# A change to a kernel

A Trainium2 kernel in raw Bass. Each change is traced through the code before it is run; then its result is given, and at the end why.

## The inputs

From the reference program:

~~~python
kernel_name = 'mk_decoder_postln_d1_seqx_r4_bf3e67'
~~~

The reference program's inputs, by name, type and shape:

~~~text
x: float32 [32, 256, 256]
fside_BxSxS_0: float32 [32, 256, 256]
ctx_1024: float32 [32, 77, 256]
mask_Bx16xSxS_bk1: bool [32, 16, 256, 256]
L0_attn_Wqkv: float32 [768, 256]
L0_attn_Wproj: float32 [256, 256]
L0_attn_bproj: float32 [256]
L0_xattn_Wq: float32 [1024, 256]
L0_xattn_bq: float32 [1024]
L0_xattn_Wk: float32 [1024, 256]
L0_xattn_bk: float32 [1024]
L0_xattn_Wgk: float32 [1024, 256]
L0_xattn_bgk: float32 [1024]
L0_xattn_Wv: float32 [1024, 256]
L0_xattn_bv: float32 [1024]
L0_xattn_Wgv: float32 [1024, 256]
L0_xattn_bgv: float32 [1024]
L0_xattn_Wo: float32 [256, 1024]
L0_xattn_bo: float32 [256]
L0_ffn_gate_weight: float32 [8, 256]
L0_ffn_ln_gamma: float32 [256]
L0_ffn_ln_beta: float32 [256]
L0_ffn_wi: float32 [8, 256, 1024]
L0_ffn_wo: float32 [8, 1024, 256]
L0_ffn_conf_w1: float32 [128, 256]
L0_ffn_conf_b1: float32 [128]
L0_ffn_conf_w2: float32 [1, 128]
L0_ffn_conf_b2: float32 [1]
L0_ffn_comp_w: float32 [1, 256]
L0_ffn_comp_b: float32 [1]
~~~

## The kernel

This version passes the check below. Parts that the changes do not touch are left out, as marked.

~~~python
from contextlib import ExitStack
from dataclasses import dataclass
import concourse.bass as bass
from concourse import mybir
ALU = mybir.AluOpType
ACT = mybir.ActivationFunctionType
AX = mybir.AxisListType
F32 = mybir.dt.float32
BF16 = mybir.dt.bfloat16
U8 = mybir.dt.uint8
F32R = mybir.dt.float32r
I32 = mybir.dt.int32
U32 = mybir.dt.uint32
P = 128
B, S, C = 32, 256, 256
TT = S // P
KC = C // P
LD = 16
HP = P // LD
# ... lines 20 to 24 left out
KT_TILES = (P, P, G)
PW = 3 * P
STEPS = XH * TT
E, I = 8, 1024
# ... lines 29 to 35 stand in the diff
SCALE = DK ** -0.5
NL = LD * HP + HP
RING = 2
OUTS = 4
VOUTS = 2
# ... lines 41 to 47 stand in the diff
    wproj: object
    wq: object
# ... lines 50 to 64 left out
def wait(eng, sem, value):
    if not isinstance(value, int) or value > 0:
        eng.wait_ge(sem, value)
def stand(eng, sem):
    eng.sem_inc(sem, 1)
def chain(eng, sem, b, per_batch):
    done = [0]
    def link(ins):
        done[0] += 1
        assert done[0] <= per_batch
        ins.then_inc(sem, 1)
        eng.wait_ge(sem, b * per_batch + done[0])
    return link, done
def decoder_kernel(nc, io):
# ... lines 79 to 93 stand in the diff
            def split(name, shape):
                return sb(name + "_hi", shape, F32R), sb(name + "_lo", shape, F32R)
            def sems(name, n):
                return [w.enter_context(nc.semaphore(f"{name}{i}")) for i in range(n)]
            weights = Weights(
                wqkv=split("wqkv", [P, KC, 3 * C]), wproj=sb("wproj", [P, KC, C]), wq=split("wq", [P, KC, XF]),
                wk=split("wk", [P, KC, XF]), wv=split("wv", [P, KC, XF]), wo=split("wo", [P, PAIRS, C]),
                wgate=sb("wgate", [P, KC, E]), col_bias=sb("col_bias", [P, 3, PAIRS]),
# ... lines 102 to 111 stand in the diff
            return ctx.enter_context(nc.sbuf_tensor(name, shape, dt))
        def split(name, shape):
            return sb(name + "_hi", shape, F32R), sb(name + "_lo", shape, F32R)
        def sem(name):
            return ctx.enter_context(nc.semaphore(name))
# ... lines 117 to 136 left out
        block = ctx.enter_context(nc.Block())
# ... lines 138 to 246 left out
            def store(n):
                g, j = divmod(n, PAIRS)
                c0, size = GROUPS[g]
                act.wait_ge(gk_ready, n + 1)
                act.dma_start(gk_dram[j][:, c0:c0 + size], weights.gk_out[:, n % OUTS, 0:size]
                              ).then_inc(weights.gk_stored[n % OUTS], 16)
# ... lines 253 to 300 left out
        def _(pool):
            for g, (c0, size) in enumerate(GROUPS):
                pool.wait_ge(ctx_loaded[g % 2], 16 * KC * (g // 2 + 1))
                if g >= 2:
                    pool.wait_ge(gk_full, PAIRS * (g - 1))
                    pool.wait_ge(gv_full, PAIRS // 2 * (g - 1))
                stand(pool, p_stood)
                src = ctx_in[:, g % 2, :, 0:size]
                hi, lo = (h[:, :, 0:size] for h in ctx_t[g % 2])
# ... lines 310 to 316 stand in the diff
        def split(name, shape):
            return sb(name + "_hi", shape, F32R), sb(name + "_lo", shape, F32R)
        def sem(name):
            return ctx.enter_context(nc.semaphore(name))
        def bank(name):
            return ctx.enter_context(nc.psum_tensor(name, [P, 512], F32))
        ident = consts[:, 0:P]
        before = consts[:, P:2 * P]
# ... lines 325 to 328 left out
        wgate, col_bias, row_bias = weights.wgate, weights.col_bias, weights.row_bias
# ... lines 330 to 360 left out
        prob_t = sb("prob_t", [P, 2, 3, S])
        o_t = split("o_t", [P, S])
        z2 = z
        stats = sb("stats", [P, TT, 6])
# ... lines 365 to 377 stand in the diff
        top_f = sb("top_f", [P, TT])
        rel = sb("rel", [P, TT, E])
        e_rel = sb("e_rel", [P, TT, E])
        e_sum = sb("e_sum", [P, TT])
        p_top = sb("p_top", [P, TT])
        onehot = sb("onehot", [P, TT, E])
# ... lines 384 to 390 stand in the diff
        score = [bank(f"score{i}") for i in range(4)]
# ... lines 392 to 397 left out
        mask_loaded = [sem(f"mask_loaded{i}") for i in range(2)]
# ... lines 399 to 405 stand in the diff
        exp_ready, feature_ready, lin_kv_ready = sem("exp_ready"), sem("feature_ready"), sem("lin_kv_ready")
# ... lines 407 to 417 left out
        out_full, o_rounded, o_ready = sem("out_full"), sem("o_rounded"), sem("o_ready")
        o_proj_full, o_proj_free = sem("o_proj_full"), sem("o_proj_free")
        var_ready, rstd_ready, x2_ready = sem("var_ready"), sem("rstd_ready"), sem("x2_ready")
        r_var_ready, r_rstd_ready = sem("r_var_ready"), sem("r_rstd_ready")
        normed_ready, affine_half, tok_ready = sem("normed_ready"), sem("affine_half"), sem("tok_ready")
        tok_t_full, tok_t_ready = sem("tok_t_full"), sem("tok_t_ready")
# ... lines 424 to 430 stand in the diff
        ZEROED = E * CAP // (P * TT)
        def flat(t):
            return t[:, :, :].rearrange("p a b -> p (a b)")
        def plain(t):
            return t.bitcast(F32)
        def periods(eng, period, first=1):
# ... lines 437 to 443 left out
        def _(sp):
# ... lines 445 to 448 left out
            def load_x(b):
                wait(sp, z_ready, b)
                stand(sp, sp_stood)
                sp.dma_start(x_in[:, :, :], batch_of(io["x"], b)).then_inc(x_loaded, 16)
            def load_f_t(b):
                wait(sp, f_split, b)
                stand(sp, sp_stood)
                sp.dma_start(f_t_in[:, :, :], batch_of(io["f_t"], b)[:, :, 0:S]).then_inc(f_t_loaded, 16)
            def load_mask(b, u):
                wait(sp, mask_ready, PAIRS * b + 2 * u - 2)
                stand(sp, sp_stood)
                n = STEPS // 4
# ... lines 461 to 469 stand in the diff
                sp.dma_start(k_s[:, j % RING, S:NK], gk_dram[j][:, bass.ds(b * G, G)]).then_inc(gk_loaded[j % RING], 16)
            def load_grid_values(b, i):
                wait(sp, out_full, PAIRS * b - (0 if i else PAIRS // 2))
                stand(sp, sp_stood)
                cols = slice(i * 512, i * 512 + 512)
                sp.dma_start(v_s[0:G, 2, cols], gv_dram[bass.ds(b * G, G), cols]).then_inc(gv_loaded[i], 16)
            def period(p):
                attend, front, route = parts(p)
# ... lines 478 to 482 left out
                if attend:
                    load_mask(p, 2)
                    load_grid_keys(p, 2)
                    load_grid_values(p, 1)
# ... lines 487 to 495 stand in the diff
                if attend:
# ... lines 497 to 502 stand in the diff
                    load_mask(p + 1, 1)
# ... lines 504 to 512 stand in the diff
            for i in range(OUTS):
                sp.wait_ge(weights.gk_stored[i], 16 * len(range(i, n_gk, OUTS)))
            for i in range(VOUTS):
                sp.wait_ge(weights.gv_stored[i], 16 * len(range(i, n_gv, VOUTS)))
            load_x(0)
# ... lines 518 to 524 stand in the diff
            def multiply(out, lhs, rhs, tiles, first=True, last=True, **how):
# ... lines 526 to 530 left out
                for k in range(tiles):
                    for i, (x, y) in enumerate(terms):
                        at = k * len(terms) + i
# ... lines 534 to 539 left out
            def transposed(ps, src):
                blocks = [(k, t) for k in range(KC) for t in range(TT)]
                for n, (k, t) in enumerate(blocks):
                    mm = pe.transpose(ps[:, n * P:n * P + P], src[:, t, k * P:k * P + P], ident)
                return mm
            def clear(p, j, k):
                attend, front, route = parts(p)
# ... lines 547 to 635 left out
            def others(p, j):
# ... lines 637 to 645 left out
                if j == 2 and front:
# ... lines 647 to 649 left out
                    ps = fill(p, j, 3)
# ... lines 651 to 656 left out
                if j == 3:
                    if front:
                        pe.wait_ge(feature_ready, 4 * n + 4)
                        pe.wait_ge(lin_kv_ready, n + 1)
                        for t in range(TT):
                            ps = fill(p, j, 1 + t)
# ... lines 663 to 666 left out
                if j == 4:
                    if attend:
                        values(p, 3, fill(p, j, 2))
                    if front:
                        ps = fill(p, j, 1)
                        pe.wait_ge(lin_a_ready, TT * n + TT)
                        transposed(ps, lin_a).then_inc(lin_t_full, 1)
# ... lines 674 to 680 stand in the diff
                        pe.wait_ge(lin_at_ready, n + 1)
                        for t in range(TT):
                            mm = multiply(ps[:, t * C:t * C + C], lin_at[:, :, t * P:t * P + P], wproj, KC)
                        mm.then_inc(lin_proj_full, 1)
                    if route:
                        ps = fill(p, j, 2)
# ... lines 687 to 690 left out
                if j == 6 and front:
                    pe.wait_ge(f_split, n + 1)
                    values(n, 0, fill(p, j, 2))
                    ps = fill(p, j, 1)
                    pe.wait_ge(x1_ready, n + 1)
                    transposed(ps, x1).then_inc(x1_t_full, 1)
                if j == 7:
                    if route:
                        ps = fill(p, j, 3)
# ... lines 700 to 704 left out
            def period(p):
                attend, front, route = parts(p)
# ... lines 707 to 742 left out
        def _(act):
# ... lines 744 to 836 left out
            act.wait_ge(pool_zeros, 2)
# ... lines 838 to 840 left out
        def _(dve):
            def moments(src, st, m, var, link, ready):
                for t in range(TT):
                    last = dve.bn_stats(st[:, t, :], src[:, t, :])
                link(last)
                stand(dve, dve_stood)
# ... lines 847 to 853 stand in the diff
                                             ALU.subtract, ALU.mult)
                last.then_inc(ready, 1)
            def mask_scores(p, j, m):
                s = STEPS * p + 4 * j + m
                c = column(4 * j + m)
                wait(dve, prob_ready, s - 3)
# ... lines 860 to 886 left out
            def query_features(n, link):
# ... lines 888 to 890 left out
                for k in range(KC):
                    last = dve.tensor_tensor(lin_kv[:, k, :], score[3][:, k * NL:k * NL + NL], own_head, ALU.mult)
                last.then_inc(lin_kv_ready, 1)
            def linear_out(n, link):
                for t in range(TT):
                    ps = score[1 + t]
# ... lines 897 to 900 left out
                    for k in range(KC):
                        last = dve.tensor_tensor(
# ... lines 903 to 913 left out
            def linear_norm(n):
                dve.wait_ge(l_rstd_ready, n + 1)
                wait(dve, x1_bias_ready, n)
# ... lines 917 to 921 left out
            def residual(r, link):
                dve.wait_ge(x1_bias_ready, r + 1)
                dve.wait_ge(o_proj_full, r + 1)
                dve.tensor_tensor(z2[:, :, :], o_proj[:, :].rearrange("p (t c) -> p t c", t=TT), x1_bias[:, :, :],
                                  ALU.add).then_inc(o_proj_free, 1)
# ... lines 927 to 942 stand in the diff
                                ).then_inc(logit_ready, 1)
                dve.wait_ge(logit_ready, r + 1)
                stand(dve, dve_stood)
# ... lines 946 to 948 left out
                dve.tensor_tensor(rel[:, :, :], logit[:, :, :], top[:, :, 0:1].to_broadcast([P, TT, E]),
                                  ALU.subtract).then_inc(rel_ready, 1)
            def choice(r, link):
# ... lines 952 to 955 left out
                link(dve.tensor_tensor(onehot[:, :, :], expert_no.unsqueeze(1).to_broadcast([P, TT, E]),
                                       top_f[:, :].unsqueeze(2).to_broadcast([P, TT, E]), ALU.is_equal))
                dve.tensor_tensor(seen[:, 1, :], seen[:, 0, :], onehot[:, 0, :], ALU.add).then_inc(seen_ready, 1)
            def top_weight(r, link):
# ... lines 960 to 965 stand in the diff
                                  onehot[:, :, :], ALU.mult).then_inc(own_rank_ready, 1)
# ... lines 967 to 981 stand in the diff
                    link, done = chain(dve, dve_chain, p + 1, CHAIN)
                if route:
                    rlink, rdone = chain(dve, dve_router_chain, p - 1, ROUTER_CHAIN)
                for j in range(PAIRS):
# ... lines 986 to 1030 left out
                    if j == 7 and attend and not route:
                        dve.sem_inc(own_rank_ready, 1)
# ... lines 1033 to 1044 stand in the diff
                    pool.wait_ge(mask_loaded[u % 2], 16 * (2 * b + u // 2 + 1))
                wait(pool, masked_ready, STEPS * b + 4 * (j - RING) + 4)
                stand(pool, pool_stood)
                slot, half_at = j % RING * 4, j % 2 * 4
                pool.tensor_scalar(mask_add[:, slot:slot + 4, 0:S], mask_in[:, u % 2, half_at:half_at + 4, :], MASKED,
                                   1.0, ALU.mult, ALU.mult).then_inc(mask_ready, 1)
            def split_in(b, src, halves, half_done, ready):
                pool.tensor_copy(halves[0][:, :, :], src).then_inc(half_done, 1)
# ... lines 1053 to 1065 left out
            def weigh(p, j, m):
# ... lines 1067 to 1069 left out
                pool.tensor_scalar(prob[:, m, 0:NK], prob[:, m, 0:NK], inv_total[:, c:c + 1], None,
                                   ALU.mult).then_inc(pool_weighted, 1)
            def add_rows(dst, src, n, ready):
                for t in range(TT):
                    last = pool.tensor_tensor(dst[:, t, :], src[:, t, :], row_bias[:, n, :], ALU.add)
                last.then_inc(ready, 1)
            def affine(r):
# ... lines 1077 to 1083 stand in the diff
                last.then_inc(tok_ready, 1)
            def scatter(r):
                pool.wait_ge(scatter_ready, r + 1)
                pool.wait_ge(tok_ready, r + 1)
                stand(pool, pool_stood)
# ... lines 1089 to 1095 stand in the diff
                n = p + 1
                for j in range(PAIRS):
# ... lines 1098 to 1114 left out
                    if j == 2:
                        if attend:
                            pool.wait_ge(x1_ready, p + 1)
                            wait(pool, o_proj_free, p)
# ... lines 1119 to 1127 stand in the diff
                        split_f(n)
# ... lines 1129 to 1135 stand in the diff
            pool.memset(lin_v[:, :, :, P:NL], 1.0).then_inc(pool_zeros, 1)
            pool.wait_ge(pool_zeros, 2)
            periods(pool, period)
            pool.wait_ge(scattered, 32 * B)
# ... lines 1140 to 1150 left out
    return slice(i * DK, i * DK + DK)
def is_zero(b):
# ... lines 1153 to 1159 stand in the diff
        def split(name, shape):
            return sb(name + "_hi", shape, F32R), sb(name + "_lo", shape, F32R)
        def sem(name):
            return ctx.enter_context(nc.semaphore(name))
        def flat(t):
            return t[:, :, :].rearrange("p a b -> p (a b)")
# ... lines 1166 to 1178 stand in the diff
        slots_loaded = [sem("slots_loaded0"), sem("slots_loaded1")]
        wi_loaded = [sem("wi_loaded0"), sem("wi_loaded1")]
        wo_loaded = [sem("wo_loaded0"), sem("wo_loaded1")]
        weight_rounded, weight_split = sem("weight_rounded"), sem("weight_split")
        t_full, slots_rounded, slots_split = sem("t_full"), sem("slots_rounded"), sem("slots_split")
# ... lines 1184 to 1192 stand in the diff
            src, halves = (wi_in[i], wi[i]) if n < PIECES // 2 else (wo_in[i], wo[i])
            cols = slice(n % (PIECES // 2) * PIECE, (n % (PIECES // 2) + 1) * PIECE)
            return [flat(t)[:, cols] for t in (src,) + halves]
        block = ctx.enter_context(nc.Block())
        def all_experts(eng, expert):
            for i in range(2):
                expert(0, i, False)
            with eng.Fori(1, E // 2 - 1) as g:
                for i in range(2):
                    expert(g, i, False)
            for i in range(2):
                expert(E // 2 - 1, i, i == 1)
        def following(g, i):
            return (g, 1) if i == 0 else (g + 1, 0)
        @block.sync
# ... lines 1208 to 1236 stand in the diff
                terms = [(lhs[0], rhs[0]), (lhs[0], rhs[1]), (lhs[1], rhs[0])]
# ... lines 1238 to 1240 left out
            def transposes(g, i):
                pe.wait_ge(slots_loaded[i], 16 * g + 16)
                for k in range(KC):
                    for t in range(ST):
                        mm = pe.transpose(ps_t[k][:, t * P:t * P + P], slots_in[i][:, t, k * P:k * P + P], ident)
                    mm.then_inc(t_full, 1)
            def expert(g, i, last):
                e = 2 * g + i
                pe.wait_ge(slots_split, KC * e + KC)
                pe.wait_ge(weight_split, PIECES * e + PIECES // 2)
                for f in range(IT):
                    wait(pe, gelu_ready, IT * e + f - 1)
                    for k in range(KC):
                        mm = products(ps_h[f % 2][:, :], [w[:, k, f * P:f * P + P] for w in wi[i]],
                                      [x[:, k, :] for x in slots_t], k == 0, k == KC - 1)
                    mm.then_inc(h_full, 1)
                if not last:
                    transposes(*following(g, i))
                pe.wait_ge(weight_split, PIECES * e + PIECES)
                for v in range(ST // 2):
                    wait(pe, o_ready, 2 * e + v - 1)
                    for u in (2 * v, 2 * v + 1):
                        for f in range(IT):
                            if u == 0:
                                pe.wait_ge(hidden_split, IT * e + f + 1)
                            mm = products(ps_o[v][:, (u % 2) * C:(u % 2) * C + C],
                                          [h[:, f, u * P:u * P + P] for h in hidden],
                                          [w[:, f, :] for w in wo[i]], f == 0, f == IT - 1)
                    mm.then_inc(o_full, 1)
# ... lines 1270 to 1272 left out
        def _(act):
            def weight(g, i, n):
                if n % (PIECES // 2) == 0:
                    act.wait_ge(wo_loaded[i] if n else wi_loaded[i], 16 * g + 16)
                src, hi, lo = piece(i, n)
                act.activation(hi, src, ACT.Copy).then_inc(weight_rounded, 1)
            def slots(g, i):
                for k in range(KC):
                    act.wait_ge(t_full, KC * (2 * g + i) + k + 1)
                    act.activation(slots_t[0][:, k, :], ps_t[k][:, :], ACT.Copy).then_inc(slots_rounded, 1)
            def expert(g, i, last):
                e = 2 * g + i
                for f in range(IT):
                    wait(act, hidden_split, IT * e + f - 1)
                    act.wait_ge(h_full, IT * e + f + 1)
                    act.activation(gelu[:, f % 2, :], ps_h[f % 2][:, :], ACT.Gelu).then_inc(gelu_ready, 1)
                    act.wait_ge(gelu_ready, IT * e + f + 1)
                    act.activation(hidden[0][:, f, :], gelu[:, f % 2, :], ACT.Copy).then_inc(hidden_rounded, 1)
                if not last:
                    slots(*following(g, i))
                    for n in range(PIECES):
                        weight(*following(g, i), n)
            slots(0, 0)
            for n in range(PIECES):
                weight(0, 0, n)
            all_experts(act, expert)
        @block.vector
        def _(dve):
            def plain(t):
                return t.bitcast(F32)
            def weight(g, i, n):
                dve.wait_ge(weight_rounded, PIECES * (2 * g + i) + n + 1)
                src, hi, lo = piece(i, n)
                dve.tensor_tensor(lo, src, plain(hi), ALU.subtract).then_inc(weight_split, 1)
            def slots(g, i):
                for k in range(KC):
# ... lines 1309 to 1468 stand in the diff
    def channels_first(w):
        return w.T.reshape(-1, P, w.shape[0]).transpose(1, 0, 2)
# ... lines 1471 to 1475 left out
    consts = np.concatenate([
        np.eye(P), np.triu(np.ones((P, P)), 1), np.ones((P, P)),
        head[:, None] == head[None], head[:, None] == np.arange(HP)[None],
        np.broadcast_to(np.arange(E)[None], (P, E))], axis=1).astype(np.float32)
# ... lines 1480 to 1509 left out
    io = {name: nc.dram_tensor("in_" + name, a.shape, mybir.dt.from_np(a.dtype), kind="ExternalInput").ap()
          for name, a in arrays.items()}
# ... lines 1512 to 1516 left out
~~~

## The check

Each version is built for the chip and then run in the instruction-level simulator with its race detector on. The run must end, and the outputs must be finite and agree with the reference within bounds. A version can fail by a data race, a semaphore race, a deadlock, NaN or inf, wrong values, a read of memory that it has not written, or a refusal by the build. The simulator fills memory that was never written with NaN and refuses most reads of bytes that still belong to an earlier tile.

## Change 1, to the kernel above

~~~diff
--- before.py
+++ after.py
@@ -29,7 +29,8 @@
 CAP = 512
 ST = CAP // P
 IT = I // P
-TILES = B * TT
+ROW = 2 * C + 2
+BEYOND = 1e5
 EPS_LIN = 1e-6
 EPS_LN = 1e-5
 MASKED = -1e30
@@ -41,7 +42,7 @@
 GROUP = 6 * G
 GROUPS = [(c, min(GROUP, B * G - c)) for c in range(0, B * G, GROUP)]
 CHAIN = 10
-ROUTER_CHAIN = 17
+ROUTER_CHAIN = 16
 @dataclass
 class Weights:
     wqkv: object
@@ -79,15 +80,11 @@
     with ExitStack() as keep:
         def dram(name, shape):
             return nc.dram_tensor(name, shape, F32, kind="Internal").ap()
-        x2_dram = dram("x2_dram", [B, P, TT, C])
-        slots_dram = dram("slots_dram", [E * CAP, C])
-        rows_dram = dram("rows_dram", [E * CAP, C])
-        consts = keep.enter_context(nc.sbuf_tensor("consts", [P, 3 * P + NL + E], F32))
-        weight = keep.enter_context(nc.sbuf_tensor("weight", [P, TILES], F32))
-        gather_at = keep.enter_context(nc.sbuf_tensor("gather_at", [P, TILES], I32))
-        half_pow = keep.enter_context(nc.sbuf_tensor("half_pow", [P, TT], F32))
+        slots_dram = dram("slots_dram", [E * CAP, ROW])
         gk_dram = dram("gk_dram", [PAIRS, P, B * G])
         gv_dram = dram("gv_dram", [B * G, XF])
+        consts = keep.enter_context(nc.sbuf_tensor("consts", [P, 3 * P + NL + E], F32))
+        half_pow = keep.enter_context(nc.sbuf_tensor("half_pow", [P, 2 * TT], F32))
         with ExitStack() as w:
             def sb(name, shape, dt=F32):
                 return w.enter_context(nc.sbuf_tensor(name, shape, dt))
@@ -102,10 +99,8 @@
                 row_bias=sb("row_bias", [P, 4, C]), gk_out=sb("gk_out", [P, OUTS, GROUP]),
                 gv_out=sb("gv_out", [P, VOUTS, XF]), gk_stored=sems("gk_stored", OUTS), gv_stored=sems("gv_stored", VOUTS))
             prepare(nc, io, consts, weights, gk_dram, gv_dram)
-            attention_and_router(nc, io, consts, weights, weight, gather_at, half_pow, x2_dram, slots_dram, gk_dram,
-                                 gv_dram)
-        experts(nc, io, consts, slots_dram, rows_dram)
-        combine(nc, io, weight, gather_at, half_pow, x2_dram, rows_dram)
+            attention_and_router(nc, io, consts, weights, half_pow, slots_dram, gk_dram, gv_dram)
+        experts(nc, io, consts, half_pow, slots_dram)
 def prepare(nc, io, consts, weights, gk_dram, gv_dram):
     with ExitStack() as ctx:
         def sb(name, shape, dt=F32):
@@ -310,7 +305,7 @@
                 pool.tensor_copy(hi, src).then_inc(ctx_rounded, 1)
                 pool.wait_ge(ctx_rounded, g + 1)
                 pool.tensor_tensor(lo, src, hi.bitcast(F32), ALU.subtract).then_inc(ctx_split, 1)
-def attention_and_router(nc, io, consts, weights, weight, gather_at, half_pow, x2_dram, slots_dram, gk_dram, gv_dram):
+def attention_and_router(nc, io, consts, weights, half_pow, slots_dram, gk_dram, gv_dram):
     with ExitStack() as ctx:
         def sb(name, shape, dt=F32):
             return ctx.enter_context(nc.sbuf_tensor(name, shape, dt))
@@ -365,13 +360,16 @@
         mv = sb("mv", [P, TT, 2])
         var_eps = sb("var_eps", [P, TT])
         rstd = sb("rstd", [P, TT])
-        x2 = sb("x2", [P, TT, C])
-        tok = sb("tok", [P, TT, C])
+        row = sb("row", [P, TT, ROW])
+        tok, x2, row_weight, row_token = row[:, :, 0:C], row[:, :, C:2 * C], row[:, :, 2 * C], row[:, :, 2 * C + 1]
+        base = sb("base", [P, TT, C])
+        token = sb("token", [P, TT])
+        above = sb("above", [P, 1])
         tok_t = sb("tok_t", [P, KC, S])
         r_stats = sb("r_stats", [P, TT, 6])
         r_mv = sb("r_mv", [P, TT, 2])
-        r_var = sb("r_var", [P, TT])
-        r_rstd = sb("r_rstd", [P, TT])
+        r_var = sb("r_var", [P, 2, TT])
+        r_rstd = sb("r_rstd", [P, 2, TT])
         logit = sb("logit", [P, TT, E])
         top = sb("top", [P, TT, 8])
         top_at = sb("top_at", [P, TT, 8], U32)
@@ -384,7 +382,6 @@
         seen = sb("seen", [P, TT, E])
         own_rank = sb("own_rank", [P, TT, E])
         rank = sb("rank", [P, TT])
-        kept_rank = sb("kept_rank", [P, TT])
         beyond = sb("beyond", [P, TT])
         slot_f = sb("slot_f", [P, TT])
         scatter_at = sb("scatter_at", [P, TT], I32)
@@ -399,7 +396,7 @@
         x_split, f_split, f_rounded = sem("x_split"), sem("f_split"), sem("f_rounded")
         x_rounded = sem("x_rounded")
         slots_zeroed, scattered = sem("slots_zeroed"), sem("scattered")
-        x2_stored, x2_free = sem("x2_stored"), sem("x2_free")
+        base_ready, base_stored, rows_free = sem("base_ready"), sem("base_stored"), sem("rows_free")
         pool_zeros, dve_zeros = sem("pool_zeros"), sem("dve_zeros")
         lin_kv_full, lin_q_full, lin_sum_full = sem("lin_kv_full"), sem("lin_q_full"), sem("lin_sum_full")
         lin_out_full, lin_t_full, lin_proj_full = sem("lin_out_full"), sem("lin_t_full"), sem("lin_proj_full")
@@ -424,7 +421,7 @@
         logits_full, logit_ready = sem("logits_full"), sem("logit_ready")
         rel_ready, e_rel_ready = sem("rel_ready"), sem("e_rel_ready")
         seen_ready, rank_full, own_rank_ready = sem("seen_ready"), sem("rank_full"), sem("own_rank_ready")
-        scatter_ready = sem("scatter_ready")
+        scatter_ready, token_ready = sem("scatter_ready"), sem("token_ready")
         dve_chain, dve_router_chain = sem("dve_chain"), sem("dve_router_chain")
         dve_stood, pool_stood, sp_stood = sem("dve_stood"), sem("pool_stood"), sem("sp_stood")
         block = ctx.enter_context(nc.Block())
@@ -461,9 +458,9 @@
                 sp.dma_start(mask_in[:, u % 2, :, :], batch_of(io["mask"], b, slice(u * n, u * n + n))
                              ).then_inc(mask_loaded[u % 2], 16)
             def store(b):
-                sp.wait_ge(x2_ready, b + 1)
+                sp.wait_ge(base_ready, b + 1)
                 stand(sp, sp_stood)
-                sp.dma_start(batch_of(x2_dram, b), x2[:, :, :]).then_inc(x2_stored, 16)
+                sp.dma_start(batch_of(io["out"], b), base[:, :, :]).then_inc(base_stored, 16)
             def load_grid_keys(b, j):
                 wait(sp, score_full, STEPS * b + 4 * (j - RING) + 4)
                 stand(sp, sp_stood)
@@ -487,9 +484,6 @@
                     load_grid_keys(p, 3)
                     load_mask(p, 3)
                     load_grid_keys(p, 4)
-                if route:
-                    store(p - 1)
-                if attend:
                     load_grid_keys(p, 5)
                 if front:
                     load_mask(p + 1, 0)
@@ -497,6 +491,8 @@
                     load_grid_keys(p, 6)
                 if front:
                     load_grid_values(p + 1, 0)
+                if route:
+                    store(p - 1)
                 if attend:
                     load_grid_keys(p, 7)
                 if front:
@@ -504,9 +500,9 @@
                     load_grid_keys(p + 1, 0)
                     load_grid_keys(p + 1, 1)
                 if route:
-                    sp.wait_ge(x2_stored, 16 * p)
+                    sp.wait_ge(base_stored, 16 * p)
                 if attend:
-                    sp.sem_inc(x2_free, 1)
+                    sp.sem_inc(rows_free, 1)
             load_x_t(0)
             load_f_t(0)
             n_gk, n_gv = grid_tiles()
@@ -518,7 +514,7 @@
             sp.wait_ge(pool_zeros, 1)
             slot_rows = slots_dram.rearrange("(n p t) c -> n p (t c)", p=P, t=TT)
             for n in range(ZEROED):
-                sp.dma_start(slot_rows[n], tok[:, :, :].rearrange("p t c -> p (t c)")).then_inc(slots_zeroed, 16)
+                sp.dma_start(slot_rows[n], flat(row)).then_inc(slots_zeroed, 16)
             periods(sp, period)
         @block.tensor
         def _(pe):
@@ -674,7 +670,7 @@
                     if route:
                         ps = fill(p, j, 3)
                         pe.wait_ge(tok_ready, p)
-                        transposed(ps, tok).then_inc(tok_t_full, 1)
+                        transposed(ps, row).then_inc(tok_t_full, 1)
                 if j == 5:
                     if front:
                         ps = fill(p, j, 1)
@@ -847,7 +843,8 @@
                 for t in range(TT):
                     last = dve.bn_aggr(m[:, t, :], st[:, t, :])
                 link(last)
-                dve.tensor_scalar(var[:, :], m[:, :, 1], EPS_LN, None, ALU.add).then_inc(ready, 1)
+                if ready is not None:
+                    dve.tensor_scalar(var[:, :], m[:, :, 1], EPS_LN, None, ALU.add).then_inc(ready, 1)
             def normalise(dst, src, m, rs, ready):
                 for t in range(TT):
                     last = dve.tensor_scalar(dst[:, t, :], src[:, t, :], m[:, t, 0:1], rs[:, t:t + 1],
@@ -927,16 +924,18 @@
                 dve.wait_ge(o_proj_free, r + 1)
                 moments(z2, stats, mv, var_eps, link, var_ready)
             def attended(r, link):
-                dve.wait_ge(x2_free, r + 1)
+                dve.wait_ge(rows_free, r + 1)
+                dve.wait_ge(slots_zeroed, 16 * ZEROED)
+                wait(dve, scattered, 32 * r)
                 dve.wait_ge(rstd_ready, r + 1)
                 normalise(x2, z2, mv, rstd, x2_ready)
                 dve.wait_ge(x2_ready, r + 1)
-                moments(x2, r_stats, r_mv, r_var, link, r_var_ready)
+                moments(x2, r_stats, r_mv, None, link, None)
+                dve.tensor_scalar(r_var[:, 0, :], r_mv[:, :, 1], EPS_LN, None, ALU.add)
+                dve.tensor_scalar(r_var[:, 1, :], r_mv[:, :, 1], EPS_LN / 4, None, ALU.add).then_inc(r_var_ready, 1)
             def tokens(r):
-                dve.wait_ge(slots_zeroed, 16 * ZEROED)
-                wait(dve, scattered, 32 * r)
                 dve.wait_ge(r_rstd_ready, r + 1)
-                normalise(tok, x2, r_mv, r_rstd, normed_ready)
+                normalise(tok, x2, r_mv, r_rstd[:, 0, :], normed_ready)
             def logits(r, link):
                 dve.wait_ge(logits_full, r + 1)
                 dve.tensor_copy(logit[:, :, :], score[2][:, 0:TT * E].rearrange("p (t e) -> p t e", e=E)
@@ -960,6 +959,9 @@
                 dve.wait_ge(e_rel_ready, r + 1)
                 link(dve.tensor_reduce(e_sum[:, :], e_rel[:, :, :], AX.X, ALU.add))
                 link(dve.reciprocal(p_top[:, :], e_sum[:, :]))
+                dve.tensor_scalar(row_weight, p_top[:, :], 0.5, None, ALU.mult)
+                link(dve.tensor_copy(row_token, token[:, :]))
+                link(dve.tensor_scalar(token[:, :], token[:, :], float(S), None, ALU.add))
             def slots(r, link):
                 dve.wait_ge(rank_full, r + 1)
                 dve.tensor_tensor(own_rank[:, :, :], score[3][:, 0:TT * E].rearrange("p (t e) -> p t e", e=E),
@@ -967,15 +969,10 @@
                 dve.wait_ge(own_rank_ready, r + 2)
                 link(dve.tensor_reduce(rank[:, :], own_rank[:, :, :], AX.X, ALU.add))
                 link(dve.tensor_tensor(seen[:, 0, :], seen[:, 1, :], onehot[:, 1, :], ALU.add))
-                link(dve.scalar_tensor_tensor(out=kept_rank[:, :], in0=rank[:, :], scalar=float(CAP), in1=rank[:, :],
-                                              op0=ALU.is_lt, op1=ALU.mult))
                 link(dve.tensor_scalar(beyond[:, :], rank[:, :], float(CAP), float(2 * E * CAP), ALU.is_ge, ALU.mult))
-                link(dve.scalar_tensor_tensor(out=slot_f[:, :], in0=top_f[:, :], scalar=float(CAP), in1=kept_rank[:, :],
+                link(dve.scalar_tensor_tensor(out=slot_f[:, :], in0=top_f[:, :], scalar=float(CAP), in1=rank[:, :],
                                               op0=ALU.mult, op1=ALU.add))
                 dve.tensor_tensor(scatter_at[:, :], slot_f[:, :], beyond[:, :], ALU.add).then_inc(scatter_ready, 1)
-                link(dve.tensor_copy(gather_at[:, bass.ds(r * TT, TT)], slot_f[:, :]))
-                link(dve.scalar_tensor_tensor(out=weight[:, bass.ds(r * TT, TT)], in0=rank[:, :], scalar=float(CAP),
-                                              in1=p_top[:, :], op0=ALU.is_lt, op1=ALU.mult))
             def period(p):
                 attend, front, route = parts(p)
                 if front:
@@ -1033,12 +1030,32 @@
                 assert not front or done[0] == CHAIN, done
                 assert not route or rdone[0] == ROUTER_CHAIN, rdone
             dve.memset(seen[:, :, :], 0.0).then_inc(dve_zeros, 1)
+            dve.tensor_reduce(above[:, :], before.unsqueeze(1), AX.X, ALU.add).then_inc(token_ready, 1)
+            dve.wait_ge(token_ready, 1)
+            for t in range(TT):
+                last = dve.tensor_scalar(token[:, t:t + 1], above[:, :], float(-TT), float(TT * (P - 1) + t), ALU.mult,
+                                         ALU.add)
+            last.then_inc(token_ready, 1)
+            dve.wait_ge(token_ready, 2)
             dve.wait_ge(dve_zeros, 1)
             periods(dve, period, first=2)
         @block.gpsimd
         def _(pool):
             def power(dst, src, ready):
-                pool.tensor_tensor(dst[:, :], src[:, :], half_pow[:, :], ALU.pow).then_inc(ready, 1)
+                pool.tensor_tensor(dst[:, :], src[:, :], half_pow[:, 0:TT], ALU.pow).then_inc(ready, 1)
+            def router_power():
+                pool.tensor_tensor(r_rstd[:, :, :].rearrange("p k t -> p (k t)"),
+                                   r_var[:, :, :].rearrange("p k t -> p (k t)"), half_pow[:, :], ALU.pow
+                                   ).then_inc(r_rstd_ready, 1)
+            def bases(r):
+                pool.wait_ge(rows_free, r + 1)
+                pool.wait_ge(x2_ready, r + 1)
+                pool.wait_ge(r_rstd_ready, r + 1)
+                stand(pool, pool_stood)
+                for t in range(TT):
+                    last = pool.tensor_scalar(base[:, t, :], x2[:, t, :], r_mv[:, t, 0:1], r_rstd[:, 1, t:t + 1],
+                                              ALU.subtract, ALU.mult)
+                last.then_inc(base_ready, 1)
             def mask(b, j):
                 u = j // 2
                 if j % 2 == 0:
@@ -1077,7 +1094,7 @@
                 pool.wait_ge(normed_ready, r + 1)
                 for n, op in ((2, ALU.mult), (3, ALU.add)):
                     for t in range(TT):
-                        last = pool.tensor_tensor(tok[:, t, :], tok[:, t, :], row_bias[:, n, :], op)
+                        last = pool.tensor_tensor(row[:, t, 0:C], row[:, t, 0:C], row_bias[:, n, :], op)
                     if n == 2:
                         last.then_inc(affine_half, 1)
                         pool.wait_ge(affine_half, r + 1)
@@ -1089,7 +1106,7 @@
                 for t in range(TT):
                     pool.indirect_dma_start(
                         out=slots_dram, out_offset=bass.IndirectOffsetOnAxis(ap=scatter_at[:, t:t + 1], axis=0),
-                        in_=tok[:, t, :], in_offset=None, bounds_check=last_slot, oob_is_err=False
+                        in_=row[:, t, :], in_offset=None, bounds_check=last_slot, oob_is_err=False
                     ).then_inc(scattered, 16)
             def period(p):
                 attend, front, route = parts(p)
@@ -1119,9 +1136,11 @@
                             add_rows(x1_bias, x1, 1, x1_bias_ready)
                         if route:
                             pool.wait_ge(r_var_ready, p)
-                            power(r_rstd, r_var, r_rstd_ready)
+                            router_power()
                     if j == 3 and route:
                         affine(p - 1)
+                    if j == 4 and route:
+                        bases(p - 1)
                     if j == 5 and front:
                         pool.wait_ge(l_var_ready, n + 1)
                         power(l_rstd, l_var, l_rstd_ready)
@@ -1129,7 +1148,8 @@
                     if j == 7 and route:
                         scatter(p - 1)
             last_slot = pool.to_reg(E * CAP - 1)
-            pool.memset(tok[:, :, :], 0.0).then_inc(pool_zeros, 1)
+            pool.memset(row[:, :, 0:2 * C + 1], 0.0)
+            pool.memset(row[:, :, 2 * C + 1:ROW], BEYOND).then_inc(pool_zeros, 1)
             pool.memset(half_pow[:, :], -0.5)
             pool.memset(mask_add[:, :, S:NK], 0.0)
             pool.memset(prob[:, :, NK:PW], 0.0)
@@ -1153,7 +1173,7 @@
     return isinstance(b, int) and b == 0
 def batch_of(ap, b, rows=slice(None)):
     return ap[bass.ds(b, 1), :, rows, :].rearrange("b p r c -> p (b r) c")
-def experts(nc, io, consts, slots_dram, rows_dram):
+def experts(nc, io, consts, half_pow, slots_dram):
     with ExitStack() as ctx:
         def sb(name, shape, dt=F32):
             return ctx.enter_context(nc.sbuf_tensor(name, shape, dt))
@@ -1166,13 +1186,18 @@
         ident = consts[:, 0:P]
         wi_in = [sb(f"wi_in{i}", [P, KC, I]) for i in range(2)]
         wo_in = [sb(f"wo_in{i}", [P, IT, C]) for i in range(2)]
-        slots_in = [sb(f"slots_in{i}", [P, ST, C]) for i in range(2)]
+        slots_in = [sb(f"slots_in{i}", [P, ST, ROW]) for i in range(2)]
         wi = [split(f"wi{i}", [P, KC, I]) for i in range(2)]
         wo = [split(f"wo_e{i}", [P, IT, C]) for i in range(2)]
         slots_t = split("slots_t", [P, KC, CAP])
         gelu = sb("gelu", [P, 2, CAP])
         hidden = split("hidden", [P, IT, CAP])
-        rows = sb("rows", [P, ST, C])
+        y = [sb(f"y{i}", [P, ST, C]) for i in range(2)]
+        token = [sb(f"token_at{i}", [P, ST], I32) for i in range(2)]
+        st = sb("st", [P, 2, 6])
+        m = sb("m", [P, 2, 2, 2])
+        var = sb("var", [P, 2, 2])
+        root = sb("root", [P, 2, 2])
         ps_t = [ctx.enter_context(nc.psum_tensor(f"ps_t{i}", [P, 512], F32)) for i in range(2)]
         ps_h = [ctx.enter_context(nc.psum_tensor(f"ps_h{i}", [P, 512], F32)) for i in range(2)]
         ps_o = [ctx.enter_context(nc.psum_tensor(f"ps_o{i}", [P, 512], F32)) for i in range(2)]
@@ -1184,9 +1209,12 @@
         h_full, gelu_ready = sem("h_full"), sem("gelu_ready")
         hidden_rounded, hidden_split = sem("hidden_rounded"), sem("hidden_split")
         o_full, o_ready = sem("o_full_e"), sem("o_ready_e")
-        rows_stored, e_stood = sem("rows_stored"), sem("e_stood")
+        token_ready, y_chain = sem("token_ready_e"), sem("y_chain")
+        var_done, root_done, y_ready = sem("var_done"), sem("root_done"), sem("y_ready")
+        out_stored = [sem("out_stored0"), sem("out_stored1")]
+        e_stood, v_stood, g_stood = sem("e_stood"), sem("v_stood"), sem("g_stood")
         slot_tiles = slots_dram.rearrange("(e t p) c -> e p t c", t=ST, p=P)
-        row_tiles = rows_dram.rearrange("(e t p) c -> e p t c", t=ST, p=P)
+        out_rows = io["out"].rearrange("b p t c -> (b p t) c")
         PIECES = IT
         PIECE = 2 * KC * I // PIECES
         def piece(i, n):
@@ -1208,29 +1236,17 @@
         def _(sp):
             def load(g, i):
                 e = 2 * g + i
-                wait(sp, t_full, KC * (e - 2) + KC)
+                wait(sp, o_ready, 2 * (e - 1))
                 wait(sp, weight_split, PIECES * (e - 2) + PIECES)
                 stand(sp, e_stood)
                 sp.dma_start(slots_in[i][:, :, :], batch_of(slot_tiles, e)).then_inc(slots_loaded[i], 16)
                 sp.dma_start(wi_in[i][:, :, :], batch_of(io["wi"], e)).then_inc(wi_loaded[i], 16)
                 sp.dma_start(wo_in[i][:, :, :], batch_of(io["wo_e"], e)).then_inc(wo_loaded[i], 16)
-            def store(g, i):
-                e = 2 * g + i
-                sp.wait_ge(o_ready, 2 * e + 2)
-                stand(sp, e_stood)
-                sp.dma_start(batch_of(row_tiles, e), rows[:, :, :]).then_inc(rows_stored, 16)
             load(0, 0)
             load(0, 1)
-            load(1, 0)
-            load(1, 1)
-            with sp.Fori(2, E // 2) as g:
+            with sp.Fori(1, E // 2) as g:
                 for i in range(2):
-                    store(g - 2, i)
                     load(g, i)
-            for g in (E // 2 - 2, E // 2 - 1):
-                for i in range(2):
-                    store(g, i)
-            sp.wait_ge(rows_stored, 16 * E)
         @block.tensor
         def _(pe):
             def products(out, lhs, rhs, first, last):
@@ -1309,160 +1325,80 @@
                     dve.wait_ge(slots_rounded, KC * (2 * g + i) + k + 1)
                     dve.tensor_tensor(slots_t[1][:, k, :], ps_t[k][:, :], plain(slots_t[0][:, k, :]),
                                       ALU.subtract).then_inc(slots_split, 1)
+            def tokens(g, i):
+                dve.wait_ge(slots_loaded[i], 16 * g + 16)
+                wait(dve, out_stored[i], 16 * ST * g)
+                dve.tensor_copy(token[i][:, :], slots_in[i][:, :, 2 * C + 1]).then_inc(token_ready, 1)
+            def outputs(g, i, v):
+                e = 2 * g + i
+                dve.wait_ge(o_full, 2 * e + v + 1)
+                for u in range(2):
+                    t = 2 * v + u
+                    last = dve.scalar_tensor_tensor(out=y[i][:, t, :], in0=ps_o[v][:, u * C:u * C + C],
+                                                    scalar=slots_in[i][:, t, 2 * C:2 * C + 1],
+                                                    in1=slots_in[i][:, t, C:2 * C], op0=ALU.mult, op1=ALU.add)
+                last.then_inc(o_ready, 1)
+                dve.wait_ge(o_ready, 2 * e + v + 1)
+                for u in range(2):
+                    last = dve.bn_stats(st[:, u, :], y[i][:, 2 * v + u, :])
+                last.then_inc(y_chain, 1)
+                dve.wait_ge(y_chain, 2 * (2 * e + v) + 1)
+                stand(dve, v_stood)
+                for u in range(2):
+                    last = dve.bn_aggr(m[:, v, u, :], st[:, u, :])
+                last.then_inc(y_chain, 1)
+                dve.wait_ge(y_chain, 2 * (2 * e + v) + 2)
+                dve.tensor_scalar(var[:, v, :], m[:, v, :, 1], EPS_LN / 4, None, ALU.add).then_inc(var_done, 1)
+            def norm(g, i, v):
+                dve.wait_ge(root_done, 2 * (2 * g + i) + v + 1)
+                for u in range(2):
+                    t = 2 * v + u
+                    last = dve.tensor_scalar(y[i][:, t, :], y[i][:, t, :], m[:, v, u, 0:1], root[:, v, u:u + 1],
+                                             ALU.subtract, ALU.mult)
+                last.then_inc(y_ready, 1)
             def expert(g, i, last):
                 e = 2 * g + i
+                tokens(g, i)
                 for f in range(IT):
                     dve.wait_ge(hidden_rounded, IT * e + f + 1)
                     dve.tensor_tensor(hidden[1][:, f, :], gelu[:, f % 2, :], plain(hidden[0][:, f, :]),
                                       ALU.subtract).then_inc(hidden_split, 1)
+                    if f == 0 and not (is_zero(g) and i == 0):
+                        norm(g - 1 + i, 1 - i, 1)
                 if not last:
                     slots(*following(g, i))
                     for n in range(PIECES):
                         weight(*following(g, i), n)
-                for v in range(ST // 2):
-                    dve.wait_ge(o_full, 2 * e + v + 1)
-                    wait(dve, rows_stored, 16 * e)
-                    dve.tensor_copy(rows[:, 2 * v:2 * v + 2, :],
-                                    ps_o[v][:, :].rearrange("p (t c) -> p t c", t=2)).then_inc(o_ready, 1)
+                outputs(g, i, 0)
+                norm(g, i, 0)
+                outputs(g, i, 1)
+                if last:
+                    norm(g, i, 1)
             slots(0, 0)
             for n in range(PIECES):
                 weight(0, 0, n)
             all_experts(dve, expert)
-def combine(nc, io, weight, gather_at, half_pow, x2_dram, rows_dram):
-    R = 4
-    with ExitStack() as ctx:
-        def sb(name, shape, dt=F32):
-            return ctx.enter_context(nc.sbuf_tensor(name, shape, dt))
-        def sem(name):
-            return ctx.enter_context(nc.semaphore(name))
-        at = sb("at", [P, R, TT], I32)
-        w = sb("w", [P, R, TT])
-        got = sb("got", [P, R, TT, C])
-        base = sb("base", [P, R, TT, C])
-        y = sb("y", [P, R, TT, C])
-        res = sb("res", [P, R, TT, C])
-        st = sb("st", [P, R, TT, 6])
-        m = sb("m", [P, R, TT, 2])
-        var = sb("var", [P, R, TT])
-        root = sb("root", [P, R, TT])
-        offset = sb("offset", [P, R, TT])
-        at_ready, w_ready = sem("at_ready"), sem("w_ready")
-        gathered = [sem(f"gathered{i}") for i in range(R)]
-        base_in = [sem(f"base_in{i}") for i in range(R)]
-        stored = [sem(f"stored{i}") for i in range(R)]
-        y_ready, var_done, root_done = sem("y_ready"), sem("var_done"), sem("root_done")
-        offset_ready, res_ready = sem("offset_ready"), sem("res_ready")
-        steps, stood, c_sp_stood, c_pool_stood = (
-            sem("c_steps"), sem("c_stood"), sem("c_sp_stood"), sem("c_pool_stood"))
-        STEPS_C = 2
-        block = ctx.enter_context(nc.Block())
-        def rings(eng, batch):
-            for i in range(R):
-                batch(0, i, i)
-            with eng.Fori(1, B // R) as g:
-                for i in range(R):
-                    batch(g, i, g * R + i)
-        @block.sync
-        def _(sp):
-            def load(g, i, b):
-                wait(sp, y_ready, b - R + 1)
-                stand(sp, c_sp_stood)
-                sp.dma_start(base[:, i, :, :], batch_of(x2_dram, b)).then_inc(base_in[i], 16)
-            def store(g, i, b):
-                sp.wait_ge(res_ready, b + 1)
-                stand(sp, c_sp_stood)
-                sp.dma_start(batch_of(io["out"], b), res[:, i, :, :]).then_inc(stored[i], 16)
-            for i in range(R):
-                load(0, i, i)
-            with sp.Fori(1, B // R) as g:
-                for i in range(R):
-                    load(g, i, g * R + i)
-                    store(g - 1, i, g * R + i - R)
-            for i in range(R):
-                store(B // R - 1, i, B - R + i)
-            for i in range(R):
-                sp.wait_ge(stored[i], 16 * (B // R))
         @block.gpsimd
         def _(pool):
-            last_slot = pool.to_reg(E * CAP - 1)
-            def gather(g, i, b):
-                pool.wait_ge(at_ready, b + 1)
-                wait(pool, y_ready, b - R + 1)
-                stand(pool, c_pool_stood)
-                for t in range(TT):
+            last_token = pool.to_reg(B * S - 1)
+            def scatter(g, i, v):
+                pool.wait_ge(y_ready, 2 * (2 * g + i) + v + 1)
+                stand(pool, g_stood)
+                for t in (2 * v, 2 * v + 1):
                     pool.indirect_dma_start(
-                        out=got[:, i, t, :], out_offset=None, in_=rows_dram,
-                        in_offset=bass.IndirectOffsetOnAxis(ap=at[:, i, t:t + 1], axis=0),
-                        bounds_check=last_slot, oob_is_err=False).then_inc(gathered[i], 16)
-            def power(i, b):
-                pool.wait_ge(var_done, b + 1)
-                pool.tensor_tensor(root[:, i, :], var[:, i, :], half_pow[:, :], ALU.pow).then_inc(root_done, 1)
-            gather(0, 0, 0)
-            gather(0, 1, 1)
-            for i in range(2, R):
-                gather(0, i, i)
-                power(i - 2, i - 2)
-            with pool.Fori(1, B // R) as g:
-                for i in range(R):
-                    gather(g, i, g * R + i)
-                    power((i - 2) % R, g * R + i - 2)
-            for b in (B - 2, B - 1):
-                power(b % R, b)
-        @block.scalar
-        def _(act):
-            def batch(g, i, b):
-                act.wait_ge(offset_ready, b + 1)
-                wait(act, stored[i], 16 * g)
-                for t in range(TT):
-                    last = act.activation(res[:, i, t, :], y[:, i, t, :], ACT.Identity, bias=offset[:, i, t:t + 1],
-                                          scale=root[:, i, t:t + 1])
-                last.then_inc(res_ready, 1)
-            rings(act, batch)
-        @block.vector
-        def _(dve):
-            def pick(g, i, b):
-                dve.tensor_copy(at[:, i, :], gather_at[:, bass.ds(b * TT, TT)]).then_inc(at_ready, 1)
-                dve.tensor_scalar(w[:, i, :], weight[:, bass.ds(b * TT, TT)], 0.5, None, ALU.mult).then_inc(w_ready, 1)
-            def front(g, i, b):
-                dve.wait_ge(w_ready, b + 1)
-                dve.wait_ge(gathered[i], 32 * g + 32)
-                dve.wait_ge(base_in[i], 16 * g + 16)
-                wait(dve, res_ready, b - R + 1)
-                for t in range(TT):
-                    last = dve.scalar_tensor_tensor(out=y[:, i, t, :], in0=got[:, i, t, :], scalar=w[:, i, t:t + 1],
-                                                    in1=base[:, i, t, :], op0=ALU.mult, op1=ALU.add)
-                last.then_inc(y_ready, 1)
-                dve.wait_ge(y_ready, b + 1)
-                for t in range(TT):
-                    last = dve.bn_stats(st[:, i, t, :], y[:, i, t, :])
-                last.then_inc(steps, 1)
-                dve.wait_ge(steps, STEPS_C * b + 1)
-                stand(dve, stood)
-                for t in range(TT):
-                    last = dve.bn_aggr(m[:, i, t, :], st[:, i, t, :])
-                last.then_inc(steps, 1)
-                dve.wait_ge(steps, STEPS_C * b + 2)
-                dve.tensor_scalar(var[:, i, :], m[:, i, :, 1], EPS_LN / 4, None, ALU.add).then_inc(var_done, 1)
-            def back(i, b):
-                dve.wait_ge(root_done, b + 1)
-                dve.scalar_tensor_tensor(out=offset[:, i, :], in0=m[:, i, :, 0], scalar=-1.0, in1=root[:, i, :],
-                                         op0=ALU.mult, op1=ALU.mult).then_inc(offset_ready, 1)
-            def ring(g, last=False):
-                for i in range(R):
-                    b = g * R + i
-                    front(g, i, b)
-                    if not last:
-                        pick(g + 1, i, b + R)
-                    if i >= 2 or not is_zero(g):
-                        back((i - 2) % R, b - 2)
-            for i in range(R):
-                pick(0, i, i)
-            ring(0)
-            with dve.Fori(1, B // R - 1) as g:
-                ring(g)
-            ring(B // R - 1, last=True)
-            for b in (B - 2, B - 1):
-                back(b % R, b)
+                        out=out_rows, out_offset=bass.IndirectOffsetOnAxis(ap=token[i][:, t:t + 1], axis=0),
+                        in_=y[i][:, t, :], in_offset=None, bounds_check=last_token, oob_is_err=False
+                    ).then_inc(out_stored[i], 16)
+            def expert(g, i, last):
+                e = 2 * g + i
+                pool.wait_ge(token_ready, e + 1)
+                for v in range(2):
+                    pool.wait_ge(var_done, 2 * e + v + 1)
+                    pool.tensor_tensor(root[:, v, :], var[:, v, :], half_pow[:, 0:2], ALU.pow).then_inc(root_done, 1)
+                    scatter(g, i, v)
+            all_experts(pool, expert)
+            for i in range(2):
+                pool.wait_ge(out_stored[i], 16 * ST * (E // 2))
 def _layout(a):
     import numpy as np
     f = {k: np.asarray(v) for k, v in a.items()}
~~~

### Trace

1. Hunks in order.
- Constants: `ROW = 514`, `BEYOND = 1e5`, `ROUTER_CHAIN` 17 to 16, `TILES` gone.
- Top level: `x2_dram`, `rows_dram`, `weight`, `gather_at` removed; `slots_dram` rows widened to 514; `half_pow` becomes [P, 4].
- Attention: one `row` tile holds tok, x2, weight and token; `base`, `token`, `above` added; `r_var`/`r_rstd` become [P, 2, TT]; semaphores `base_ready`, `base_stored`, `rows_free`, `token_ready`.
- SP: `store` writes `base` to `out`, later in the period.
- DVE: `attended`, `tokens`, `top_weight`, `slots` and the prologue altered.
- Pool: `router_power`, `bases`, two memsets, a wider scatter.
- Experts: combine folded in (`y`, `token`, `m`, `var`, `root`); Pool scatters to `out`. `combine` removed.

2. Does the chain count hold? Three links leave `slots` (`kept_rank`, `gather_at`, `weight`). Two enter `top_weight` (`row_token`, `token`). `moments` still links twice. 17 - 3 + 2 = 16, which the assert on `rdone` wants.

3. Token numbers. `before` is the strict upper triangle, so partition p sums to 127 - p. Then `token[p,t] = -2(127-p) + 254 + t = 2p + t`. `out_rows` is "(b p t) c", so batch 0 maps right; each `top_weight` copies, then adds 256. Batch 31 ends at 31*256 + 255 = 8191, which is `B * S - 1`. The copy and the add are each linked, and `token_ready` 2 is awaited before the loop. Indices are exact in fp32.

4. Initial fill. The first memset on `row` has no increment; only the second raises `pool_zeros`. Could SP read columns not yet zeroed? The GPSIMD page of the Trainium skill says a core starts instruction N+1 after finishing its share of N, and completion needs all eight cores. Both memsets cover the same partitions, so the second one's completion covers the first. SP then issues 16 stores of 256 rows: 4096 = `E * CAP`. Every slot holds zeros and 1e5.

5. When is `row` overwritten? `attended` waits `slots_zeroed` 256, `scattered` 32r and `rows_free` r+1 before x2 is touched. For r=0, `rows_free` 1 comes from SP's period 0, which has no store. For r=1, SP in period 1 does `store(0)`, waits `base_stored` 16, then increments to 2. So `bases(0)` has read x2, `r_mv` and `r_rstd` before they change. The last period p=32 waits 512, so every base store has landed before experts begin. The scatter reads `row_weight` and `row_token`: must `top_weight` precede `scatter_ready`? The call lines are left out, but the removed end of `slots` read `p_top`, which `top_weight` writes, so the call comes before `slots`.

6. Can moving `store(p - 1)` deadlock SP? It waits `base_ready` p from Pool's j=4. `bases(p-1)` waits `rows_free` p, given at the end of SP's period p-1, `x2_ready` and `r_rstd_ready`, both already needed by j=2 and j=3. Loads of keys 5 and 6 and mask (p+1, 0) go ahead of the store; key 7 follows it and is not needed by Pool's j=4. The new `scattered` wait stands in `attended(r)` instead of `tokens(r)`: `scatter(r-1)` sits at Pool's j=7 of period r, and its inputs come from DVE's `slots(r-1)`, earlier in DVE order. The exact j of `attended` is left out, but `router_power` at j=2 of period r+1 consumes its result, and `residual(r)` needs `o_proj_full` of batch r first. No cycle shows.

7. Values of `base`. The old path for a dropped token gave `y = x2` with LN at `EPS_LN / 4`; `r_var[:, 1, :]` uses that epsilon, and `bases` subtracts the mean and multiplies by `r_rstd[:, 1, t]`. It agrees. A dropped token gets `slot_f + 8192`, past 4095, so the scatter skips it and `base` stays. Removing `kept_rank` changes only dropped rows; for rank below 512 it equals `rank`.

8. Expert loads. `load` waits `o_ready >= 2(e-1)`: e=2 waits 2, expert 0's two outputs; e=7 waits 12, expert 5's. All reads of `slots_in[i]` (transposes, token copy, weight and x2 operands) precede those increments, the transposes through `t_full`, `slots_rounded`, `slots_split`, `h_full` and `o_full`. PE in expert 1 wants `slots_loaded[0]` 32, whose load needs only expert 0. No cycle.

9. Expert output by hand.
- e=0: `tokens` takes `token_ready` to 1; `outputs(0)` takes `o_ready` to 1, `y_chain` to 2, `var_done` to 1; Pool makes `root_done` 1; `norm` makes `y_ready` 1; Pool scatters t=0,1. `outputs(1)` gives `var_done` 2, Pool `root_done` 2, and Pool stops at `y_ready` 2.
- e=1: after the first hidden split, `norm(g - 1 + i, 1 - i, 1)` is norm(0, 0, 1), waiting `root_done` 2; `y_ready` becomes 2. Pool goes on to `token_ready` 2, already given.
- e=2: the same call is norm(0, 1, 1), expert 1. `tokens(1, 0)` waits `out_stored[0]` 64, four scatters of 16, whose last data came in e=1.
- e=7: `last` runs norm(3, 1, 1); Pool's final wait is 16*4*4 = 256 per parity, four experts each.

10. Reuse inside experts. `var[:, v]` is rewritten after DVE waited that v's `root_done`. `root[:, v]` is rewritten only after a later `var_done`, which DVE issues after the norm that read it. `m[:, 1]` of e is read in e+1 before `outputs(e+1, 1)`. `st` is re-used after the `y_chain` wait. Scatter v=0 reads t=0,1 while `outputs(1)` writes t=2,3. `y[i]` and `token[i]` are protected by the `out_stored[i]` wait. `ps_o[v]` is released by `o_ready` after its only reader.

11. Operands. `scalar_tensor_tensor` takes one PSUM tensor plus an SBUF pointer scalar and an SBUF tensor; the VectorE limit of one PSUM input holds. Pool touches SBUF only. `half_pow[:, 0:2]` matches [P, 2]. Empty slots give y=0 and var=EPS/4, finite, and index 100000 exceeds 8191, so nothing lands.

12. Scatters into `out`. Two or more may be in flight; do they touch the same row? Each token occupies one slot, so indices are unique. The pre-change scatter likewise named two unordered writes on one table, but the detector's view across experts is not printed, and this stays a small doubt.

13. Space. Experts: 2112 + 32768 + 16448 + 65536 + 8192 + 4096 + 32768 + 8192 = 170112 bytes plus small tiles, well under about 208 KiB. Attention grows by about 1.6 KiB; its total cannot be formed.

14. Weighing: no wait lacks its increment, and no buffer is rewritten before its reader is done. The riskiest new access is the unsynchronised-looking rewrite of `y[i]` and `token[i]` under Pool's scatters, closed by `wait(dve, out_stored[i], 16 * ST * g)`. Remaining doubt lies in unseen space and in how the detector treats overlapping scatters. The forecast is a pass.

Verdict before the run: it passes the check (chance of passing: 85 in 100).

### Result

The version passed the check. It also gave the right result on a Trainium2 chip.

## Why change 1 passed

A near version failed with a data race:

~~~text
RaceCondition: Single-core race (core 0)
WRITE(token_at0) without proper synchronization with prior op READ(token_at0) that updates out_stored0 to 16, but this WRITE only waited on out_stored0 >= 0.
Prior Instruction I-8707 :  PL DMACopy out=[dt.float32@out_set:[[256, 8192], [1, 256]]] in=[dt.float32@y0_set:[[1024, 128], [1, 256]], dt.int32@token_at0_set:[[4, 128], [1, 1]], R[Pool_val_8191_8700]] queue=qPoolDynamic mode=Copy oob_is_err=False cce_op=AluOpType.bypass single_packet=False ant_dge_precooked=False  update:S[out_stored0]+=16
[cut]
~~~

From that version to this one:

~~~diff
--- before.py
+++ after.py
@@ -1328,9 +1328,8 @@
             def tokens(g, i):
                 dve.wait_ge(slots_loaded[i], 16 * g + 16)
+                wait(dve, out_stored[i], 16 * ST * g)
                 dve.tensor_copy(token[i][:, :], slots_in[i][:, :, 2 * C + 1]).then_inc(token_ready, 1)
             def outputs(g, i, v):
                 e = 2 * g + i
-                if v == 0:
-                    wait(dve, out_stored[i], 16 * ST * g)
                 dve.wait_ge(o_full, 2 * e + v + 1)
                 for u in range(2):
~~~

The easiest place to break was the reuse of `token[i]`. Pool's indirect DMAs read their row indices from `token[i][:, t:t + 1]`, and two experts later DVE overwrites that tile in `tokens`.

In this version `wait(dve, out_stored[i], 16 * ST * g)` stands directly before that `tensor_copy`. For g=1 it is 64: four scatters of 16, all of the previous same-parity expert. At 64 every one has landed, so none still reads its indices. DVE runs in order, so the same wait also covers the later rewrite of `y[i]` in `outputs`.

The near version had the same wait, but under `if v == 0` in `outputs`, after `tokens`. That covered `y[i]` and left `token[i]` open. Its message names a READ of token_at0 by the DMA I-8707, which reads y0 and raises out_stored0 to 16, and a WRITE that "only waited on out_stored0 >= 0". The writing instruction is not printed; it is likely the `tensor_copy` in `tokens(1, 0)`.

The rule comes from the message, and the Trainium skill's DMA page agrees: the ordering a kernel author has is the completion semaphore, once its full count has arrived. The near version on a chip is not run.

The trace in hindsight. The forecast was right. Step 10 decided it: "`y[i]` and `token[i]` are protected by the `out_stored[i]` wait", with step 9's count of 64 behind it, and step 14 named that same access as the riskiest. 

Step 6 rested partly on left-out lines, as it said of the j of `attended`; step 5's call order was inferred from the removed lines that read `p_top`. The pass settles step 12's doubt about overlapping scatters into `out` for the detector, and step 13's doubt about attention space for the build. The right result on the chip comes from a run of its own.

To carry over. When a scatter's index tile is double-buffered and rewritten, check that the wait for the scatters' full completion count stands before the index rewrite itself, not only before the later rewrite of the data tile.
